# A change to a kernel

A Trainium2 kernel in raw Bass. Each change is traced through the code before it is run; then its result is given, and at the end why.

## The inputs

The reference program's inputs, by name, type and shape:

~~~text
x: float32 [32, 64, 1024]
itok_B_0_15: int32 [32]
itok_B_6_15: int32 [32]
L0_cond_W: float32 [1024, 1024]
L0_cond_lora_A: float32 [16, 1024, 16]
L0_cond_lora_B: float32 [16, 16, 1024]
L0_attn_A_log: float32 [1024, 16]
L0_attn_D: float32 [1024]
L0_attn_x_proj_w: float32 [64, 1024]
L0_attn_dt_proj_w: float32 [1024, 32]
L0_attn_dt_proj_b: float32 [1024]
L0_cond2_base_weight: float32 [1024, 1024]
L0_cond2_base_bias: float32 [1024]
L0_cond2_lora_A_w: float32 [32, 16, 1024]
L0_cond2_lora_B_w: float32 [32, 1024, 16]
L0_ffn_router_w: float32 [4, 1024]
L0_ffn_A: float32 [4, 16, 1024]
L0_ffn_B: float32 [4, 1024, 16]
~~~

## The kernel

This version passes the check below. Parts that the changes do not touch are left out, as marked.

~~~python
import concourse.bass as bass
from concourse import mybir
from contextlib import ExitStack
P = 128
BATCHES, STEPS, D = 32, 64, 1024
R = 16
GROUPS = 8
GB_ = BATCHES // GROUPS
T = GB_ * STEPS
TT = T // P
K = D // P
DTR = 32
E = 4
EM = E * R
HS = R // 2
UNIT = HS * P
UNITS = 4
QT = 32
NQ = T // QT
LAG = 3
NDA, NH, NHC, NDT = 2, 2, 4, 4
LORA2_SCALE = 16.0 / 16.0 ** 0.5
JOBS = {(j, u): [] for j in range(K) for u in range(UNITS)}
# ... lines 24 to 49 left out
LATE = {("dtz", i) for i in range(K + 2) if i != K} | {("Bst", 0)}
BANK, LAST_JOB = {}, {}
# ... lines 52 to 58 left out
OF_PREVIOUS = {"mid", "h2T", "mid2", "gate", "gm", "out"}
OF_NEXT = {"xT", "xr", "cond", "xproj", "Bst"}
def layer_kernel(nc, x, ids1, ids2, W, loraA, loraB, A_log, Dw, xproj_w, dtproj_w, dtproj_b,
                 W2, bias2, lora2A, lora2B, router_w, expA, expB, out):
    fp32, fr, i32 = mybir.dt.float32, mybir.dt.float32r, mybir.dt.int32
    ALU, ACT, AX = mybir.AluOpType, mybir.ActivationFunctionType, mybir.AxisListType
    DynSlice = bass.DynSlice
    ctx = ExitStack()
    with ctx:
        def sb(name, shape, dt=fp32):
            return ctx.enter_context(nc.sbuf_tensor(name, shape, dt))
        def sem(name):
            return ctx.enter_context(nc.semaphore(name))
# ... lines 72 to 74 left out
        own_rank = sb("own_rank", [P, TT, GB_ * R])
        use_hi = sb("use_hi", [P, 1])
        use_lo = sb("use_lo", [P, 1])
        before = sb("before", [P, E, E])
        idx = sb("idx", [1, 2, BATCHES], i32)
        Wsb = sb("Wsb", [P, K, D])
        negA = sb("negA", [P, K, R])
        Dsb = sb("Dsb", [P, K])
        xprojT = sb("xprojT", [P, K, 2 * DTR])
        dtprojT = sb("dtprojT", [DTR + 1, D])
        FT = sb("FT", [P, K, EM + E])
        G2 = sb("G2", [P, K, EM + E + GB_ * R])
        cF = sb("cF", [P, EM + E])
        bias_sb = sb("bias_sb", [P, K])
        expBT = sb("expBT", [EM, D])
        xin = sb("xin", [P, 4, TT, 2 * P])
        xT = sb("xT", [P, K, T])
        GA = sb("GA", [P, K, GB_ * R])
        GBA2 = sb("GBA2", [P, D])
        B2g = sb("B2g", [P, K, GB_ * R])
        FB = sb("FB", [P, EM + E])
        low = sb("low", [P, T])
        u = sb("u", [P, K, T])
        dtin = sb("dtin", [DTR + 1, T])
        BC = sb("BC", [2 * DTR, T])
        Bhl = sb("Bhl", [P, 2, NQ * R], fr)
        Bst = sb("Bst", [P, NQ * R], fr)
        Bd = sb("Bd", [P, NQ, R, QT], fr)
        Cb = sb("Cb", [P, UNITS, UNIT])
        x1 = sb("x1", [P, TT, D])
        x1T = sb("x1T", [P, K, T])
        h2m = sb("h2m", [P, TT, GB_ * R])
        mids = sb("mids", [P, TT, EM + E])
# ... lines 108 to 116 left out
        Du = sb("Du", [P, 4, T])
        parts = sb("parts", [P, 2, T], fr)
        stack = sb("stack", [P, 2, P // QT, TT, P], fr)
        dA = sb("dA", [P, NDA, GB_ * HS * STEPS])
        h = sb("h", [P, NH, UNIT])
        hC = sb("hC", [P, NHC, UNIT])
        xres = sb("xres", [P, 2, TT, P])
        W2c = [x1T[:, 0:4, :].rearrange("p k t -> p (k t)"), x1T[:, 4:8, :].rearrange("p k t -> p (k t)"),
               x1[:, 0, :], x1[:, 1, :]]
        G_n = h[0:EM + E, 1, :]
        hCf = hC[:, :, :].rearrange("p a c -> p (a c)")
        xproj_n = hCf[0:2 * DTR, 0:D]
        F_n = hCf[0:EM + E, D:2 * D]
        expB_n = hCf[:, 2 * D:2 * D + K * EM].rearrange("p (k m) -> p k m", k=K)
        dtproj_n = hCf[:, 2 * D + K * EM:2 * D + K * EM + K * DTR].rearrange("p (k m) -> p k m", k=K)
        dBx = [ctx.enter_context(nc.psum_tensor(f"dBx{i}", [P, UNIT], fp32)) for i in range(2)]
        yp = [ctx.enter_context(nc.psum_tensor(f"yp{i}", [P, 512], fp32)) for i in range(2)]
        jb = [ctx.enter_context(nc.psum_tensor(f"jb{i}", [P, 512], fp32)) for i in range(2)]
        parts_scratch = nc.dram_tensor("parts_scratch", [2, 2, QT, P // QT, T], fp32, kind="Internal").ap()
        c_scratch = nc.dram_tensor("c_scratch", [GROUPS, UNITS, UNIT], fp32, kind="Internal").ap()
        s_idx, s_W0, s_W1, s_par, s_setw, s_F = map(sem, ["idx_in", "W0_in", "W1_in", "params_in", "proj_in", "F_in"])
        s_W2 = [sem(f"W2c{i}_in") for i in range(4)]
        xin_in = [sem(f"xin{i}_in") for i in range(4)]
        ga_in, gb_in, a2_in, b2_in = map(sem, ["ga_in", "gb_in", "a2_in", "b2_in"])
        stack_in = [sem("stack0_in"), sem("stack1_in")]
        xres_in = [sem("xres0_in"), sem("xres1_in")]
        parts_out = sem("parts_out")
        cscr_out = sem("c_scratch_out")
        C_in = [sem(f"C{i}_in") for i in range(UNITS)]
        out_done = [sem("out0_done"), sem("out1_done")]
        s_cst, s_cstv, s_neg = map(sem, ["consts_made", "consts_made_dve", "negA_made"])
        set_full, set_taken, gt_full, gt_taken = map(sem, ["setup_full", "setup_taken", "gt_full", "gt_taken"])
        full, taken = {}, {}
        for _n in ["dtz", "x1T", "dtxT", "xT", "xr", "cond", "mid", "h2T", "gm", "out", "xproj", "Bst", "A2T", "FB"]:
            full[_n], taken[_n] = sem(_n + "_full"), sem(_n + "_taken")
        per_group = {"dtz": K, "x1T": K, "dtxT": K, "xT": 4, "cond": K, "out": 4, "A2T": 2}
        h2_raw, h2_masked, gated = sem("h2_raw"), sem("h2_masked"), sem("gated")
        sp_step, dtx_made, Du_made, hi_made = map(sem, ["softplus_step", "dtx_made", "Du_made", "hi_made"])
        bc_made, b_step, Bd_made = map(sem, ["bc_made", "b_step", "Bd_made"])
        gate_step, gate_exp = sem("gate_step"), sem("gate_exp")
        dA_made, dBx_full, h_made, hC_made, sum_done, x1_made = map(
            sem, ["dA_made", "dBx_full", "h_made", "hC_made", "sum_done", "x1_made"])
        pe_passed, sp_passed = sem("pe_passed"), sem("sp_passed")
        block = ctx.enter_context(nc.Block())
        def wait(eng, s, value):
            if not isinstance(value, int) or value > 0:
                eng.wait_ge(s, value)
        def wait_alone(eng, passed, *waits):
            for s, v in zip(waits[::2], waits[1::2]):
                wait(eng, s, v)
                eng.sem_inc(passed, 1)
        def nth(name, G, i):
            return per_group.get(name, 1) * G + i + 1
        def group_of(name, G):
            return G - 1 if name in OF_PREVIOUS else G + 1 if name in OF_NEXT else G
        def jobs_of(G, j, un):
            first, last = isinstance(G, int) and G == 0, isinstance(G, int) and G == GROUPS - 1
            for name, i in JOBS[j, un]:
                if first and (name in OF_PREVIOUS or (name == "x1T" and i < 0)):
                    continue
                if last and (name in OF_NEXT or (name in ("dtz", "dtxT") and i >= K)):
                    continue
                yield name, i, group_of(name, G)
        def groups(eng, body):
            body(0)
            with eng.Fori(1, GROUPS - 1) as G:
                body(G)
            body(GROUPS - 1)
        x_tok = x.rearrange("b s d -> (b s) d").rearrange("(g tt p) d -> g p tt d", tt=TT, p=P)
        out_tok = out.rearrange("b s d -> (b s) d").rearrange("(g tt p) d -> g p tt d", tt=TT, p=P)
        def of_group(ap, G):
            return ap[G] if isinstance(G, int) else ap[DynSlice(G, 1)].rearrange("o p tt d -> (o p) tt d")
        def load_x(eng, G, i):
            wait(eng, taken["xT"], 4 * (G - 1) + i + 1)
            eng.dma_start(xin[:, i, :, :], of_group(x_tok, G)[:, :, 2 * P * i:2 * P * (i + 1)]).then_inc(xin_in[i], 16)
        @block.sync
        def _(sp_e):
            def load_adapters(G, which, table, dst, s):
                for b in range(GB_):
                    v = sp_e.value_load(idx[0:1, which, DynSlice(G * GB_ + b, 1)], min_val=0, max_val=table.shape[0] - 1)
                    sp_e.dma_start(dst(b), table[DynSlice(v, 1)].rearrange(
                        "o (k p) r -> p (o k) r" if table.shape[1] == D else "o r d -> (o r) d",
                        **({"p": P} if table.shape[1] == D else {}))).then_inc(s, 16)
            def load_lora_a(G):
                wait_alone(sp_e, sp_passed, full["xr"], G)
                load_adapters(G, 0, loraA, lambda b: GA[:, :, R * b:R * (b + 1)], ga_in)
            def load_lora_b(G):
                wait_alone(sp_e, sp_passed, full["cond"], K * G)
                load_adapters(G, 0, loraB, lambda b: GBA2[R * b:R * (b + 1), :], gb_in)
            def load_lora2(G):
                wait_alone(sp_e, sp_passed, full["A2T"], 2 * G)
                load_adapters(G, 1, lora2A, lambda b: GBA2[64 + R * b:64 + R * (b + 1), :], a2_in)
                wait_alone(sp_e, sp_passed, full["FB"], G)
                load_adapters(G, 1, lora2B, lambda b: B2g[:, :, R * b:R * (b + 1)], b2_in)
            def put_stack(g, i):
                t, par = K * g + i, i % 2
                for hl, made in enumerate([hi_made, taken["dtxT"]]):
                    wait_alone(sp_e, sp_passed, made, t + 1, stack_in[par], 32 * (K // 2 * g + i // 2))
                    sp_e.dma_start(parts_scratch[par, hl].rearrange("p a t -> a p t"),
                                   parts[:, hl, :].bitcast(fp32)).then_inc(parts_out, 16)
                wait_alone(sp_e, sp_passed, parts_out, 32 * (t + 1), dBx_full, UNITS * (t - 1))
                for hl in range(2):
                    sp_e.dma_start(
                        stack[64 * hl:64 * (hl + 1), par, :, :, :].bitcast(fp32).rearrange("p a tt d -> p (a tt d)"),
                        parts_scratch[par, hl].rearrange("p a t -> p (a t)").unsqueeze(0).to_broadcast([2, QT, P // QT * T]))\
                        .then_inc(stack_in[par], 16)
            def load_xres(G, j, t):
                wait(sp_e, x1_made, t - 1)
                sp_e.dma_start(xres[:, j % 2, :, :], of_group(x_tok, G)[:, :, P * j:P * (j + 1)])\
                    .then_inc(xres_in[j % 2], 16)
            def put_c(G):
                wait(sp_e, bc_made, 3 * G + 3)
                dst = c_scratch[G] if isinstance(G, int) else c_scratch[DynSlice(G, 1)].rearrange("o a c -> (o a) c")
                for hh in range(2):
                    for p in range(2):
                        sp_e.dma_start(
                            dst[2 * hh + p].rearrange("(b n t) -> n b t", b=2, n=HS),
                            BC[48 + HS * hh:48 + HS * (hh + 1), p * P:(p + 1) * P].rearrange("n (b t) -> n b t", b=2))\
                            .then_inc(cscr_out, 16)
            def spread_c(G, un):
                if un == 0:
                    wait(sp_e, cscr_out, 64 * G + 64)
                wait(sp_e, hC_made, UNITS * K * G - UNITS + un + 1)
                src = c_scratch[G] if isinstance(G, int) else c_scratch[DynSlice(G, 1)].rearrange("o a c -> (o a) c")
                sp_e.dma_start(Cb[:, un, :], src[un:un + 1, :].to_broadcast([P, UNIT])).then_inc(C_in[un], 16)
            def store(G, i):
                wait_alone(sp_e, sp_passed, taken["out"], 4 * G + i + 1)
                tt, half = i // 2, i % 2
                sp_e.dma_start(of_group(out_tok, G)[:, tt, half * 512:(half + 1) * 512], obuf[:, i % 2, :])\
                    .then_inc(out_done[i % 2], 16)
            sp_e.dma_start(idx[0:1, 0, :], ids1.rearrange("(o n) -> o n", o=1)).then_inc(s_idx, 16)
            sp_e.dma_start(idx[0:1, 1, :], ids2.rearrange("(o n) -> o n", o=1)).then_inc(s_idx, 16)
            for i in range(4):
                load_x(sp_e, 0, i)
            sp_e.dma_start(xproj_n, xproj_w).then_inc(s_setw, 16)
            sp_e.dma_start(dtproj_n, dtproj_w.rearrange("(k p) r -> p k r", p=P)).then_inc(s_setw, 16)
            sp_e.dma_start(negA[:, :, :], A_log.rearrange("(k p) n -> p k n", p=P)).then_inc(s_par, 16)
            sp_e.dma_start(dtprojT[DTR:DTR + 1, :], dtproj_b.rearrange("(o n) -> o n", o=1)).then_inc(s_par, 16)
            for dst, src in ((Dsb, Dw), (bias_sb, bias2)):
                sp_e.dma_start(dst[:, :], src.rearrange("(k p) -> p k", p=P),
                               allow_slow_non_contiguous=True).then_inc(s_par, 16)
            sp_e.dma_start(F_n[0:EM, :], expA.rearrange("e r d -> (e r) d")).then_inc(s_F, 16)
            sp_e.dma_start(F_n[EM:EM + E, :], router_w).then_inc(s_F, 16)
            for e in range(E):
                sp_e.dma_start(expB_n[:, :, R * e:R * (e + 1)], expB[e].rearrange("(k p) r -> p k r", p=P))\
                    .then_inc(s_F, 16)
            for half in range(2):
                sp_e.dma_start(Wsb[:, :, half * 512:(half + 1) * 512],
                               W.rearrange("(k p) o -> p k o", p=P)[:, :, half * 512:(half + 1) * 512]).then_inc((s_W0, s_W1)[half], 16)
                if half == 0:
                    sp_e.wait_ge(s_idx, 32)
                    load_lora_a(0)
                    load_lora_b(0)
            for k in range(K):
                wait(sp_e, gt_full, k - 3)
                sp_e.dma_start(W2c[k % 4], W2[P * k:P * (k + 1), :]).then_inc(s_W2[k % 4], 16)
                if k == 3:
                    put_c(0)
            put_stack(0, 0)
            for un in range(UNITS):
                spread_c(0, un)
            def body(G):
                last = isinstance(G, int) and G == GROUPS - 1
                first = isinstance(G, int) and G == 0
                for j in range(K):
                    t = K * G + j
                    for un in range(UNITS):
                        if un == 0:
                            if j:
                                load_xres(G, j - 1, t - 1)
                            elif not first:
                                load_xres(G - 1, K - 1, t - 1)
                        if (j, un) == (0, 0) and not last:
# ... lines 290 to 314 left out
        def _(pool):
            made = 0
            def step(ins):
                nonlocal made
                made += 1
                ins.then_inc(s_cst, 1)
                pool.wait_ge(s_cst, made)
            def select(view, pattern, base, cm, op=ALU.not_equal, fill=1.0):
                step(pool.affine_select(out=view, in_=view, compare_op=op, fill=fill, base=base,
                                        pattern=pattern, channel_multiplier=cm))
            step(pool.memset(ident[:, :], 0.0))
            select(ident[:, :], [[-1, P]], 0, 1)
            step(pool.memset(own_batch[:, :], 1.0))
            v = own_batch[:, :].rearrange("p (b t) -> p b t", b=GB_)
            select(v, [[-R, GB_], [0, STEPS]], 0, 1, ALU.is_ge, 0.0)
            select(v, [[R, GB_], [0, STEPS]], R - 1, -1, ALU.is_ge, 0.0)
            step(pool.memset(own_rank[:, :, :], 0.0))
            for b in range(GB_):
                step(pool.memset(own_rank[STEPS * (b % 2):STEPS * (b % 2 + 1), b // 2, R * b:R * (b + 1)], 1.0))
            step(pool.memset(diag32[:, :], 0.0))
            for q in range(4):
                select(diag32[QT * q:QT * (q + 1), :], [[-1, QT]], 0, 1)
            step(pool.memset(before[:, :, :], 1.0))
            select(before[:, :, :], [[1, E], [-1, E]], 0, 0, ALU.is_gt, 0.0)
            for q in range(4):
                step(pool.memset(use_hi[QT * q:QT * (q + 1), :], float(q % 2 == 0)))
                step(pool.memset(use_lo[QT * q:QT * (q + 1), :], float(q % 2 == 1)))
            step(pool.memset(dtin[DTR:DTR + 1, :], 1.0))
            def make_dtx(t, i):
                pool.wait_ge(taken["dtz"], t + 1)
                wait(pool, full["dtxT"], t)
                pool.tensor_tensor(dtx[:, :], dt[:, i % NDT, :], u[:, i % K, :], ALU.mult).then_inc(dtx_made, 1)
            pool.wait_ge(taken["cond"], K)
            make_dtx(0, 0)
            make_dtx(1, 1)
            def body(G):
                for j in range(K):
                    for un in range(UNITS):
                        s = UNITS * (K * G + j) + un
                        pool.wait_ge(h_made, s + 1)
                        wait(pool, sum_done, s - NHC + 1)
                        if j == 0:
                            pool.wait_ge(C_in[un], 16 * G + 16)
                        pool.tensor_tensor(
                            hC[:, un % NHC, :].rearrange("p (n b t) -> p b n t", n=HS, b=2),
                            h[:, un % NH, :].rearrange("p (b n t) -> p b n t", n=HS, b=2),
                            Cb[:, un, :].rearrange("p (b n t) -> p b n t", n=HS, b=2), ALU.mult).then_inc(hC_made, 1)
                        for name, i, g in jobs_of(G, j, un - 1) if un else ():
                            if name == "dtz" and i != K:
                                make_dtx(K * g + i, i)
                        for name, i, g in jobs_of(G, j, un):
                            if (name, i) == ("dtz", K):
                                pool.wait_ge(taken["cond"], K * (g + 2))
                                make_dtx(K * g + i, i)
            groups(pool, body)
        @block.scalar
        def _(act):
            def softplus_parts(t, i, bank):
                act.wait_ge(full["dtz"], t + 1)
                wait(act, taken["dtz"], t)
                b = sp[:, :]
                act.activation(b, jb[bank][:, 0:T], ACT.Abs).then_inc(sp_step, 1)
                act.wait_ge(sp_step, 3 * t + 1)
                act.activation(b, b, ACT.Exp, scale=-1.0).then_inc(sp_step, 1)
                act.wait_ge(sp_step, 3 * t + 2)
                act.activation(b, b, ACT.Ln, bias=1.0).then_inc(sp_step, 1)
                wait(act, sum_done, UNITS * (t - 3))
                act.activation(Du[:, i % 4, :], u[:, i % K, :], ACT.Copy, scale=Dsb[:, i % K:i % K + 1]).then_inc(Du_made, 1)
            def decays(G, j, half, part):
                q = 2 * (K * G + j) + half
                if part == 0:
                    act.wait_ge(taken["dtz"], K * G + j + 1)
                    wait(act, h_made, 2 * (q - NDA) + 2)
                for n in range(4 * part, 4 * part + 4):
                    act.activation(
                        dA[:, half % NDA, :].rearrange("p (b n t) -> p b n t", b=GB_, n=HS)[:, :, n, 1:STEPS],
                        dt[:, j % NDT, :].rearrange("p (b t) -> p b t", b=GB_)[:, :, 1:STEPS],
                        ACT.Exp, scale=negA[:, j, HS * half + n:HS * half + n + 1]).then_inc(dA_made, 1)
            def job(name, i, g, bank):
                psum = jb[bank]
                if name == "dtz":
                    return softplus_parts(K * g + i, i, bank)
                if name in ("xr", "mid", "gate", "out"):
                    return
                if name == "mid2":
                    act.wait_ge(gate_step, GATE_STEPS * g + 2)
                    act.activation(gate[:, 1, :], gate[:, 0, :], ACT.Exp).then_inc(gate_exp, 1)
                    return
                act.wait_ge(full[name], nth(name, g, i))
                if name == "dtxT":
                    t = K * g + i
                    wait(act, parts_out, 32 * t)
                    act.activation(parts[:, 0, :], psum[:, 0:T], ACT.Copy).then_inc(hi_made, 1)
                elif name == "x1T":
                    act.activation(x1T[:, i % K, :], psum[:, 0:T], ACT.Copy).then_inc(taken[name], 1)
                elif name == "xT":
                    act.activation(xT[:, 2 * i:2 * i + 2, :].rearrange("p k t -> p (k t)"), psum[:, :], ACT.Copy)\
                        .then_inc(taken[name], 1)
                elif name == "cond":
                    wait(act, dtx_made, K * (g - 1) + i + 1)
                    wait(act, Du_made, K * (g - 1) + i + 1)
                    act.activation(u[:, i, :], psum[:, 0:T], ACT.Copy).then_inc(taken[name], 1)
                elif name == "xproj":
                    wait(act, cscr_out, 64 * g)
                    for s in out_done:
                        wait(act, s, 32 * (g - 1))
                    act.activation(dtin[0:DTR, :], psum[0:DTR, 0:T], ACT.Copy).then_inc(bc_made, 1)
                    act.activation(BC[DTR:2 * DTR, :], psum[DTR:2 * DTR, 0:T], ACT.Copy).then_inc(bc_made, 1)
                    act.activation(
                        B4[DTR:2 * DTR, :].rearrange("p (q a t) -> p q a t", q=NQ, a=4),
                        psum[DTR:2 * DTR, 0:T].rearrange("p (q t) -> p q t", q=NQ).unsqueeze(2)
                        .to_broadcast([DTR, NQ, 4, QT]), ACT.Copy).then_inc(bc_made, 1)
                elif name == "Bst":
                    act.activation(Bhl[:, 0, :], psum[:, 0:NQ * R], ACT.Copy).then_inc(b_step, 1)
                elif name == "A2T":
                    act.activation(G2[:, 4 * i:4 * i + 4, EM + E:], psum[:, 0:256].rearrange("p (k m) -> p k m", k=4),
                                   ACT.Copy).then_inc(taken[name], 1)
                elif name == "FB":
                    act.activation(FB[64:P, :], psum[64:P, 0:EM + E], ACT.Copy).then_inc(taken[name], 1)
                elif name == "h2T":
                    act.activation(low[64:P, :], psum[0:64, 0:T], ACT.Copy).then_inc(taken[name], 1)
                elif name == "gm":
                    act.activation(gm[:, :], psum[0:EM, 0:T], ACT.Copy).then_inc(taken[name], 1)
            act.add_instruction(mybir.InstLoadActFuncSet(name=nc.get_next_instruction_name(), act_func_set_id=LN_EXP_TABLES))
            act.wait_ge(s_par, 64)
            act.activation(negA[:, :, :], negA[:, :, :], ACT.Exp).then_inc(s_neg, 1)
            act.wait_ge(s_neg, 1)
            act.mul(negA[:, :, :], negA[:, :, :], -1.0).then_inc(s_neg, 1)
            act.wait_ge(s_neg, 2)
            act.wait_ge(s_cstv, 1)
            act.wait_ge(set_full, 1)
            act.activation(xprojT[:, :, :].rearrange("p k m -> p (k m)"), jb[0][:, :], ACT.Copy).then_inc(set_taken, 1)
            for i in range(2):
                act.wait_ge(set_full, 2 + i)
                act.activation(dtprojT[0:DTR, 512 * i:512 * (i + 1)], jb[1 - i][0:DTR, :], ACT.Copy).then_inc(set_taken, 1)
            for i in range(4):
                job("xT", i, 0, (i + 1) % 2)
            for i in range(2):
                act.wait_ge(set_full, 4 + i)
                act.activation(FT[:, 4 * i:4 * i + 4, :].rearrange("p k m -> p (k m)"), jb[1 - i][:, 0:4 * (EM + E)], ACT.Copy)\
                    .then_inc(set_taken, 1)
            for i in range(2):
                act.wait_ge(set_full, 6 + i)
                act.activation(expBT[:, 512 * i:512 * (i + 1)], jb[1 - i][0:EM, :], ACT.Copy).then_inc(set_taken, 1)
            for o in range(K):
                job("cond", o, 0, o % 2)
            job("xproj", 0, 0, 0)
            job("dtz", 0, 0, 1)
            job("Bst", 0, 0, 0)
# ... lines 464 to 468 left out
            for i in range(2):
                act.activation(G_n[:, 512 * i:512 * (i + 1)], yp[i][0:EM + E, :], ACT.Copy).then_inc(gt_taken, 1)
            for i in range(2):
                act.wait_ge(set_full, 8 + i)
                act.activation(G2[:, 4 * i:4 * i + 4, 0:EM + E], jb[i][:, 0:4 * (EM + E)].rearrange("p (k m) -> p k m", k=4),
                               ACT.Copy).then_inc(set_taken, 1)
            act.wait_ge(set_full, 10)
            act.activation(cF[:, :], jb[0][:, 0:EM + E], ACT.Copy).then_inc(set_taken, 1)
            def body(G):
                last = isinstance(G, int) and G == GROUPS - 1
# ... lines 479 to 497 left out
        def _(dve):
            def step_size(t, i, bank):
                dve.wait_ge(sp_step, 3 * t + 3)
                wait(dve, dA_made, R * (t - NDT + 1))
                dve.scalar_tensor_tensor(dt[:, i % NDT, :], jb[bank][:, 0:T], 0.0, sp[:, :], ALU.max, ALU.add)\
                    .then_inc(taken["dtz"], 1)
            def add_residual(G, j, t):
                dve.wait_ge(sum_done, UNITS * (t + 1))
                dve.wait_ge(xres_in[j % 2], 16 * (K // 2 * G + j // 2 + 1))
                if j == 0:
                    wait(dve, taken["out"], 4 * G)
                dve.tensor_tensor(x1[:, :, P * j:P * (j + 1)], yp[j % 2][:, 0:T].rearrange("p (tt d) -> p tt d", tt=TT),
                                  xres[:, j % 2, :, :], ALU.add).then_inc(x1_made, 1)
            def b_diagonals(G, un):
                dve.wait_ge(b_step, 4 * G + 4)
                half, p = un // 2, un % 2
                of = [P, NQ // 2, HS, QT]
                dve.tensor_tensor(
                    Bd[:, NQ // 2 * p:NQ // 2 * (p + 1), HS * half:HS * (half + 1), :],
                    Bst[:, :].bitcast(fp32).rearrange("p (q n) -> p q n", q=NQ)
                    [:, NQ // 2 * p:NQ // 2 * (p + 1), HS * half:HS * (half + 1)].unsqueeze(3).to_broadcast(of),
                    diag32[:, :].unsqueeze(1).unsqueeze(1).to_broadcast(of), ALU.mult).then_inc(Bd_made, 1)
            def te(i):
                return gate[:, i, :].rearrange("p (a e) -> p a e", a=TT)
            def ee(i):
                return beats[:, i, :].rearrange("p (a e f) -> p (a e) f", e=E, f=E)
            def gating(g, second):
                n = 6 if second else 0
                def link(ins):
                    nonlocal n
                    n += 1
                    ins.then_inc(gate_step, 1)
                    dve.wait_ge(gate_step, GATE_STEPS * g + n)
# ... lines 531 to 563 left out
            def job(name, i, g, bank):
                if name == "gate":
                    return gating(g, True)
                psum = jb[bank]
                if name == "dtz":
                    return step_size(K * g + i, i, bank)
                if name == "dtxT":
                    t = K * g + i
                    dve.wait_ge(hi_made, t + 1)
                    dve.tensor_tensor(parts[:, 1, :], psum[:, 0:T], parts[:, 0, :].bitcast(fp32), ALU.subtract)\
                        .then_inc(taken[name], 1)
                elif name == "xr":
                    dve.wait_ge(full[name], g + 1)
                    dve.tensor_tensor(low[0:64, :], psum[0:64, 0:T], own_batch[0:64, :], ALU.mult).then_inc(taken[name], 1)
                elif name == "Bst":
                    dve.wait_ge(b_step, 4 * g + 1)
                    dve.tensor_tensor(Bhl[:, 1, :], psum[:, 0:NQ * R], Bhl[:, 0, :].bitcast(fp32), ALU.subtract)\
                        .then_inc(b_step, 1)
                    dve.wait_ge(b_step, 4 * g + 2)
                    dve.tensor_scalar(Bst[:, :], Bhl[:, 0, :].bitcast(fp32), use_hi[:, :], None, ALU.mult).then_inc(b_step, 1)
                    dve.wait_ge(b_step, 4 * g + 3)
                    dve.scalar_tensor_tensor(Bst[:, :], Bhl[:, 1, :].bitcast(fp32), use_lo[:, :], Bst[:, :].bitcast(fp32),
                                             ALU.mult, ALU.add).then_inc(b_step, 1)
                elif name == "mid":
                    dve.wait_ge(h2_raw, g + 1)
                    dve.tensor_tensor(h2m[:, :, :], psum[:, 0:TT * G2W].rearrange("p (a c) -> p a c", a=TT)[:, :, EM + E:],
                                      own_rank[:, :, :], ALU.mult).then_inc(h2_masked, 1)
                elif name == "mid2":
                    dve.wait_ge(full["mid"], g + 1)
                    dve.tensor_tensor(mids[:, :, :], psum[:, 0:TT * G2W].rearrange("p (a c) -> p a c", a=TT)[:, :, 0:EM + E],
                                      cF[:, :].unsqueeze(1).to_broadcast([P, TT, EM + E]), ALU.add).then_inc(taken["mid"], 1)
                    dve.wait_ge(taken["mid"], g + 1)
                    gating(g, False)
                elif name == "out":
                    dve.wait_ge(full[name], 4 * g + i + 1)
                    if i >= 2:
                        wait(dve, out_done[i % 2], 16 * (2 * g + 1))
                    tt, half = i // 2, i % 2
                    dve.tensor_tensor(obuf[:, i % 2, :], psum[:, :], x1[:, tt, half * 512:(half + 1) * 512], ALU.add)\
                        .then_inc(taken[name], 1)
            for i in range(NDA):
                last = dve.memset(dA[:, i, :].rearrange("p (b n t) -> p (b n) t", b=GB_, n=HS)[:, :, 0:1], 0.0)
            last.then_inc(s_cstv, 1)
            dve.wait_ge(s_cst, CONSTS)
            job("xr", 0, 0, 1)
            job("dtz", 0, 0, 1)
            job("Bst", 0, 0, 0)
            for un in range(UNITS):
                b_diagonals(0, un)
            job("dtz", 1, 0, 1)
            job("dtxT", 0, 0, 0)
            def body(G):
                first, final = (isinstance(G, int) and G == g for g in (0, GROUPS - 1))
                for j in range(K):
                    t = K * G + j
                    for un in range(UNITS):
# ... lines 620 to 627 left out
                        dve.wait_ge(dA_made, R * t + HS * (half + 1))
                        wait(dve, hC_made, s - NH + 1)
                        dve.tensor_tensor_scan(h[:, un % NH, :], dA[:, half % NDA, UNIT * p:UNIT * (p + 1)], dBx[un % 2][:, :],
                                               0.0, ALU.mult, ALU.add).then_inc(h_made, 1)
                        if j == K - 1 and not final:
                            b_diagonals(G + 1, un)
                        for name, i, g in jobs_of(G, j, un - 1) if un else ():
                            if (name, i) in LATE:
                                job(name, i, g, BANK[name, i])
# ... lines 637 to 647 left out
        def _(pe):
            tenant = {}
            def mm(o, lhsT, rhs, start, stop, **kw):
                return pe.matmul(o, lhsT, rhs, start=start, stop=stop, **kw)
            def tr(o, in_, n, first=0):
                return pe.matmul(o, in_, ident[first:first + n, first:first + n], is_transpose=True, start=True, stop=True)
            def job(name, i, g, bank):
                operand = {"Bst": (bc_made, 3 * g + 3), "A2T": (a2_in, 64 * g + 64),
                           "h2T": (h2_masked, g + 1), "gm": (gated, g + 1)}.get(name, ())
                if name == "gate":
                    return
                if name == "mid2":
                    psum = jb[bank]
                    pe.wait_ge(taken["h2T"], g + 1)
                    pe.wait_ge(taken["FB"], g + 1)
                    for tt in range(TT):
                        last = mm(psum[:, G2W * tt:G2W * tt + EM + E], low[64:P, P * tt:P * (tt + 1)], FB[64:P, :],
                                  False, True, skip_group_check=True)
                    last.then_inc(full["mid"], 1)
                    return
                if operand:
                    wait_alone(pe, pe_passed, *tenant.get(bank, ()), *operand)
                elif bank in tenant:
                    wait(pe, *tenant[bank])
                tenant[bank] = (taken[name], nth(name, g, i))
                psum = jb[bank]
                if name == "dtz":
                    pe.wait_ge(bc_made, 3 * (g if i < K else g + 1) + 1)
                    last = mm(psum[:, 0:T], dtprojT[:, P * (i % K):P * (i % K + 1)], dtin[:, :], True, True)
                elif name == "dtxT":
                    pe.wait_ge(dtx_made, K * g + i + 1)
                    for tt in range(TT):
                        last = tr(psum[:, P * tt:P * (tt + 1)], dtx[:, P * tt:P * (tt + 1)], P)
                elif name == "x1T":
                    pe.wait_ge(x1_made, K * g + i + 1)
                    for tt in range(TT):
                        last = tr(psum[:, P * tt:P * (tt + 1)], x1[:, tt, P * (i % K):P * (i % K + 1)], P)
                elif name == "xT":
                    pe.wait_ge(xin_in[i], 16 * (g + 1))
                    for a in range(2):
                        for tt in range(TT):
                            c = (a * TT + tt) * P
                            last = tr(psum[:, c:c + P], xin[:, i, tt, P * a:P * (a + 1)], P)
                elif name == "xr":
                    pe.wait_ge(taken["xT"], 4 * g + 4)
                    pe.wait_ge(ga_in, 64 * g + 64)
                    for k in range(K):
                        last = mm(psum[0:64, 0:T], GA[:, k, :], xT[:, k, :], k == 0, k == K - 1)
                elif name == "cond":
                    for k in range(K):
                        mm(psum[:, 0:T], Wsb[:, k, P * i:P * (i + 1)], xT[:, k, :], k == 0, False)
                    if i == 0:
                        pe.wait_ge(taken["xr"], g + 1)
                        pe.wait_ge(gb_in, 64 * g + 64)
                    last = mm(psum[:, 0:T], GBA2[0:64, P * i:P * (i + 1)], low[0:64, :], False, True)
                elif name == "xproj":
                    pe.wait_ge(taken["cond"], K * g + K)
                    for k in range(K):
                        last = mm(psum[0:2 * DTR, 0:T], xprojT[:, k, :], u[:, k, :], k == 0, k == K - 1)
                    tenant[bank] = (bc_made, 3 * g + 3)
                elif name == "Bst":
                    for q in range(NQ):
                        last = pe.matmul(psum[:, R * q:R * (q + 1)], B4[DTR:DTR + R, P * q:P * (q + 1)],
                                         ident[DTR:DTR + R, DTR:DTR + R], is_transpose=True, start=True, stop=True)
                    tenant[bank] = (b_step, 4 * g + 2)
                elif name == "A2T":
                    for a in range(4):
                        k = 4 * i + a
                        last = tr(psum[:, 64 * a:64 * (a + 1)], GBA2[64:P, P * k:P * (k + 1)], 64, 64)
                elif name == "FB":
                    pe.wait_ge(b2_in, 64 * g + 64)
                    for k in range(K):
                        last = mm(psum[64:P, 0:EM + E], B2g[:, k, :], FT[:, k, :], k == 0, k == K - 1)
                elif name == "mid":
                    pe.wait_ge(taken["x1T"], K * g + K)
                    pe.wait_ge(taken["A2T"], 2 * g + 2)
# ... lines 724 to 728 left out
                    return
                elif name == "h2T":
                    for tt in range(TT):
                        last = tr(psum[0:64, P * tt:P * (tt + 1)], h2m[:, tt, :], P)
                elif name == "gm":
                    for tt in range(TT):
                        last = tr(psum[0:EM, P * tt:P * (tt + 1)], gmT[:, tt, :], P)
# ... lines 736 to 740 left out
            def b_times_dtx(G, j, un):
# ... lines 742 to 745 left out
                if j == 0:
                    pe.wait_ge(Bd_made, UNITS * G + un + 1)
                wait(pe, h_made, s - 1)
                for b in range(2):
                    for a in range(2):
# ... lines 751 to 756 left out
            def sum_states(G, j, un):
# ... lines 758 to 760 left out
                if un == 0:
                    wait(pe, x1_made, t - 1)
                y = yp[j % 2][:, P * p:P * (p + 1)]
                for n in range(HS):
# ... lines 765 to 771 left out
                last.then_inc(sum_done, 1)
            def set_up(bank, n):
                wait(pe, set_taken, n)
            pe.wait_ge(s_cst, CONSTS)
            pe.wait_ge(s_setw, 32)
# ... lines 777 to 779 left out
            for i in range(2):
                set_up(1 - i, i)
                for a in range(4):
                    last = tr(jb[1 - i][0:DTR, P * a:P * (a + 1)], dtproj_n[:, 4 * i + a, :], P)
                last.then_inc(set_full, 1)
            tenant[1], tenant[0] = (set_taken, 2), (set_taken, 3)
            for i in range(4):
                job("xT", i, 0, (i + 1) % 2)
            pe.wait_ge(s_F, 96)
            n = EM + E
            for i in range(2):
                wait(pe, taken["xT"], 3 + i)
                for a in range(4):
                    last = tr(jb[1 - i][:, n * a:n * (a + 1)], F_n[:, P * (4 * i + a):P * (4 * i + a + 1)], n)
                last.then_inc(set_full, 1)
            for i in range(2):
                set_up(1 - i, 4 + i)
                for a in range(4):
                    last = tr(jb[1 - i][0:EM, P * a:P * (a + 1)], expB_n[:, 4 * i + a, :], P)
                last.then_inc(set_full, 1)
            tenant[1], tenant[0] = (set_taken, 6), (set_taken, 7)
            job("xr", 0, 0, 1)
            pe.wait_ge(s_W0, 16)
            for o in range(K):
                if o == 4:
                    pe.wait_ge(s_W1, 16)
                job("cond", o, 0, o % 2)
            pe.wait_ge(s_par, 64)
            job("xproj", 0, 0, 0)
            def times_W2(k):
                pe.wait_ge(s_W2[k % 4], 16 * (k // 4 + 1))
                for c in range(2):
                    last = mm(yp[c][0:n, :], FT[:, k, :], W2c[k % 4][:, 512 * c:512 * (c + 1)], k == 0, k == K - 1)
                last.then_inc(gt_full, 1)
            times_W2(0)
            job("dtz", 0, 0, 1)
            times_W2(1)
            job("Bst", 0, 0, 0)
# ... lines 818 to 824 left out
            for i in range(2):
                for a in range(4):
                    last = tr(jb[i][:, n * a:n * (a + 1)], G_n[:, P * (4 * i + a):P * (4 * i + a + 1)], n)
                last.then_inc(set_full, 1)
            wait(pe, set_taken, 8)
            for k in range(K):
                last = mm(jb[0][:, 0:n], bias_sb[:, k:k + 1].to_broadcast([P, P]), FT[:, k, :], k == 0, k == K - 1)
            last.then_inc(set_full, 1)
            pe.wait_ge(set_taken, 10)
            def body(G):
                first = isinstance(G, int) and G == 0
# ... lines 836 to 850 left out
            G = GROUPS - 1
# ... lines 852 to 861 left out
LN_EXP_TABLES = 6
GATE_STEPS = 10
DECAYS_FIRST = (1, 2, 3)
G2W = EM + E + GB_ * R
CONSTS = 26
_INS = ['x', 'itok_B_0_15', 'itok_B_6_15', 'L0_cond_W', 'L0_cond_lora_A', 'L0_cond_lora_B', 'L0_attn_A_log', 'L0_attn_D',
        'L0_attn_x_proj_w', 'L0_attn_dt_proj_w', 'L0_attn_dt_proj_b', 'L0_cond2_base_weight', 'L0_cond2_base_bias',
        'L0_cond2_lora_A_w', 'L0_cond2_lora_B_w', 'L0_ffn_router_w', 'L0_ffn_A', 'L0_ffn_B']
def kernel(**inputs):
# ... lines 871 to 876 left out
    for name in _INS:
        a = _np.ascontiguousarray(inputs[name])
        arrays[f"in_{name}"] = a
        args.append(nc.dram_tensor(f"in_{name}", a.shape, _mybir.dt.from_np(a.dtype), kind="ExternalInput").ap())
    o = nc.dram_tensor("out_0", (BATCHES, STEPS, D), _mybir.dt.float32, kind="ExternalOutput").ap()
# ... lines 882 to 885 left out
~~~

## The check

Each version is built for the chip and then run in the instruction-level simulator with its race detector on. The run must end, and the outputs must be finite and agree with the reference within bounds. A version can fail by a data race, a semaphore race, a deadlock, NaN or inf, wrong values, a read of memory that it has not written, or a refusal by the build. The simulator fills memory that was never written with NaN and refuses most reads of bytes that still belong to an earlier tile. The race detector takes semaphore waits and drains, with what follows from them, as order. Queue order serves between TensorE's matmuls and transposes, except in the row-tile case below; on another engine it does not order a compute instruction's write after an earlier compute instruction's read, whatever the distance. It also counts as data races, when nothing orders them, two engines on one PSUM bank and 32-partition quadrant, reads included; two matmuls from different row tiles of one tiling mode into one bank and quadrant; and two Pool instructions in which different Q7 cores both read or both write the same 16 partitions, the cores being counted from each operand's start partition. A wait on an engine's compute instruction covers its earlier compute instructions. Most reads of SBUF or PSUM bytes last written under another tensor's name are refused, padding included.

## Change 1, to the kernel above

~~~diff
--- before.py
+++ after.py
@@ -81,7 +81,7 @@
         negA = sb("negA", [P, K, R])
         Dsb = sb("Dsb", [P, K])
         xprojT = sb("xprojT", [P, K, 2 * DTR])
-        dtprojT = sb("dtprojT", [DTR + 1, D])
+        dtprojT = sb("dtprojT", [3 * DTR + 2, D], fr)
         FT = sb("FT", [P, K, EM + E])
         G2 = sb("G2", [P, K, EM + E + GB_ * R])
         cF = sb("cF", [P, EM + E])
@@ -95,7 +95,7 @@
         FB = sb("FB", [P, EM + E])
         low = sb("low", [P, T])
         u = sb("u", [P, K, T])
-        dtin = sb("dtin", [DTR + 1, T])
+        dtin = sb("dtin", [3 * DTR + 2, T], fr)
         BC = sb("BC", [2 * DTR, T])
         Bhl = sb("Bhl", [P, 2, NQ * R], fr)
         Bst = sb("Bst", [P, NQ * R], fr)
@@ -123,6 +123,8 @@
         xres = sb("xres", [P, 2, TT, P])
         W2c = [x1T[:, 0:4, :].rearrange("p k t -> p (k t)"), x1T[:, 4:8, :].rearrange("p k t -> p (k t)"),
                x1[:, 0, :], x1[:, 1, :]]
+        b_raw = h[0:1, 0, :]
+        b_part = [stack[0:1, i, :, :, :].rearrange("p a tt d -> p (a tt d)") for i in range(2)]
         G_n = h[0:EM + E, 1, :]
         hCf = hC[:, :, :].rearrange("p a c -> p (a c)")
         xproj_n = hCf[0:2 * DTR, 0:D]
@@ -141,6 +143,7 @@
         stack_in = [sem("stack0_in"), sem("stack1_in")]
         xres_in = [sem("xres0_in"), sem("xres1_in")]
         parts_out = sem("parts_out")
+        s_bias, b_split, w_hi, dtin_hi, dtin_lo = map(sem, ["bias_in", "bias_split", "w_hi", "dtin_hi", "dtin_lo"])
         cscr_out = sem("c_scratch_out")
         C_in = [sem(f"C{i}_in") for i in range(UNITS)]
         out_done = [sem("out0_done"), sem("out1_done")]
@@ -251,7 +254,7 @@
             sp_e.dma_start(xproj_n, xproj_w).then_inc(s_setw, 16)
             sp_e.dma_start(dtproj_n, dtproj_w.rearrange("(k p) r -> p k r", p=P)).then_inc(s_setw, 16)
             sp_e.dma_start(negA[:, :, :], A_log.rearrange("(k p) n -> p k n", p=P)).then_inc(s_par, 16)
-            sp_e.dma_start(dtprojT[DTR:DTR + 1, :], dtproj_b.rearrange("(o n) -> o n", o=1)).then_inc(s_par, 16)
+            sp_e.dma_start(b_raw, dtproj_b.rearrange("(o n) -> o n", o=1)).then_inc(s_par, 16)
             for dst, src in ((Dsb, Dw), (bias_sb, bias2)):
                 sp_e.dma_start(dst[:, :], src.rearrange("(k p) -> p k", p=P),
                                allow_slow_non_contiguous=True).then_inc(s_par, 16)
@@ -267,6 +270,9 @@
                     sp_e.wait_ge(s_idx, 32)
                     load_lora_a(0)
                     load_lora_b(0)
+            sp_e.wait_ge(b_split, 2)
+            for i in range(2):
+                sp_e.dma_start(dtprojT[3 * DTR + i:3 * DTR + i + 1, :].bitcast(fp32), b_part[i].bitcast(fp32)).then_inc(s_bias, 16)
             for k in range(K):
                 wait(sp_e, gt_full, k - 3)
                 sp_e.dma_start(W2c[k % 4], W2[P * k:P * (k + 1), :]).then_inc(s_W2[k % 4], 16)
@@ -339,7 +345,7 @@
             for q in range(4):
                 step(pool.memset(use_hi[QT * q:QT * (q + 1), :], float(q % 2 == 0)))
                 step(pool.memset(use_lo[QT * q:QT * (q + 1), :], float(q % 2 == 1)))
-            step(pool.memset(dtin[DTR:DTR + 1, :], 1.0))
+            step(pool.memset(dtin[3 * DTR:, :].bitcast(fp32), 1.0))
             def make_dtx(t, i):
                 pool.wait_ge(taken["dtz"], t + 1)
                 wait(pool, full["dtxT"], t)
@@ -418,7 +424,9 @@
                     wait(act, cscr_out, 64 * g)
                     for s in out_done:
                         wait(act, s, 32 * (g - 1))
-                    act.activation(dtin[0:DTR, :], psum[0:DTR, 0:T], ACT.Copy).then_inc(bc_made, 1)
+                    act.activation(dtin[0:DTR, :], psum[0:DTR, 0:T], ACT.Copy).then_inc(dtin_hi, 1)
+                    act.wait_ge(dtin_hi, g + 1)
+                    act.activation(dtin[DTR:2 * DTR, :], dtin[0:DTR, :].bitcast(fp32), ACT.Copy).then_inc(bc_made, 1)
                     act.activation(BC[DTR:2 * DTR, :], psum[DTR:2 * DTR, 0:T], ACT.Copy).then_inc(bc_made, 1)
                     act.activation(
                         B4[DTR:2 * DTR, :].rearrange("p (q a t) -> p q a t", q=NQ, a=4),
@@ -437,6 +445,7 @@
                     act.activation(gm[:, :], psum[0:EM, 0:T], ACT.Copy).then_inc(taken[name], 1)
             act.add_instruction(mybir.InstLoadActFuncSet(name=nc.get_next_instruction_name(), act_func_set_id=LN_EXP_TABLES))
             act.wait_ge(s_par, 64)
+            act.activation(b_part[0], b_raw, ACT.Copy).then_inc(b_split, 1)
             act.activation(negA[:, :, :], negA[:, :, :], ACT.Exp).then_inc(s_neg, 1)
             act.wait_ge(s_neg, 1)
             act.mul(negA[:, :, :], negA[:, :, :], -1.0).then_inc(s_neg, 1)
@@ -446,7 +455,10 @@
             act.activation(xprojT[:, :, :].rearrange("p k m -> p (k m)"), jb[0][:, :], ACT.Copy).then_inc(set_taken, 1)
             for i in range(2):
                 act.wait_ge(set_full, 2 + i)
-                act.activation(dtprojT[0:DTR, 512 * i:512 * (i + 1)], jb[1 - i][0:DTR, :], ACT.Copy).then_inc(set_taken, 1)
+                c = slice(512 * i, 512 * (i + 1))
+                act.activation(dtprojT[0:DTR, c], jb[1 - i][0:DTR, :], ACT.Copy).then_inc(w_hi, 1)
+                act.wait_ge(w_hi, 2 * i + 1)
+                act.activation(dtprojT[2 * DTR:3 * DTR, c], dtprojT[0:DTR, c].bitcast(fp32), ACT.Copy).then_inc(w_hi, 1)
             for i in range(4):
                 job("xT", i, 0, (i + 1) % 2)
             for i in range(2):
@@ -575,6 +587,10 @@
                 elif name == "xr":
                     dve.wait_ge(full[name], g + 1)
                     dve.tensor_tensor(low[0:64, :], psum[0:64, 0:T], own_batch[0:64, :], ALU.mult).then_inc(taken[name], 1)
+                elif name == "xproj":
+                    dve.wait_ge(dtin_hi, g + 1)
+                    dve.tensor_tensor(dtin[2 * DTR:3 * DTR, :], psum[0:DTR, 0:T], dtin[0:DTR, :].bitcast(fp32), ALU.subtract)\
+                        .then_inc(dtin_lo, 1)
                 elif name == "Bst":
                     dve.wait_ge(b_step, 4 * g + 1)
                     dve.tensor_tensor(Bhl[:, 1, :], psum[:, 0:NQ * R], Bhl[:, 0, :].bitcast(fp32), ALU.subtract)\
@@ -605,7 +621,15 @@
                 last = dve.memset(dA[:, i, :].rearrange("p (b n t) -> p (b n) t", b=GB_, n=HS)[:, :, 0:1], 0.0)
             last.then_inc(s_cstv, 1)
             dve.wait_ge(s_cst, CONSTS)
+            dve.wait_ge(b_split, 1)
+            dve.tensor_tensor(b_part[1], b_raw, b_part[0].bitcast(fp32), ALU.subtract).then_inc(b_split, 1)
+            for i in range(2):
+                c = slice(512 * i, 512 * (i + 1))
+                dve.wait_ge(w_hi, 2 * i + 1)
+                dve.tensor_tensor(dtprojT[DTR:2 * DTR, c], jb[1 - i][0:DTR, :], dtprojT[0:DTR, c].bitcast(fp32), ALU.subtract)\
+                    .then_inc(set_taken, 1)
             job("xr", 0, 0, 1)
+            job("xproj", 0, 0, 0)
             job("dtz", 0, 0, 1)
             job("Bst", 0, 0, 0)
             for un in range(UNITS):
@@ -668,11 +692,13 @@
                 if operand:
                     wait_alone(pe, pe_passed, *tenant.get(bank, ()), *operand)
                 elif bank in tenant:
-                    wait(pe, *tenant[bank])
+                    for s, v in zip(tenant[bank][::2], tenant[bank][1::2]):
+                        wait(pe, s, v)
                 tenant[bank] = (taken[name], nth(name, g, i))
                 psum = jb[bank]
                 if name == "dtz":
                     pe.wait_ge(bc_made, 3 * (g if i < K else g + 1) + 1)
+                    pe.wait_ge(dtin_lo, (g if i < K else g + 1) + 1)
                     last = mm(psum[:, 0:T], dtprojT[:, P * (i % K):P * (i % K + 1)], dtin[:, :], True, True)
                 elif name == "dtxT":
                     pe.wait_ge(dtx_made, K * g + i + 1)
@@ -704,7 +730,7 @@
                     pe.wait_ge(taken["cond"], K * g + K)
                     for k in range(K):
                         last = mm(psum[0:2 * DTR, 0:T], xprojT[:, k, :], u[:, k, :], k == 0, k == K - 1)
-                    tenant[bank] = (bc_made, 3 * g + 3)
+                    tenant[bank] = (bc_made, 3 * g + 3, dtin_lo, g + 1)
                 elif name == "Bst":
                     for q in range(NQ):
                         last = pe.matmul(psum[:, R * q:R * (q + 1)], B4[DTR:DTR + R, P * q:P * (q + 1)],
@@ -805,6 +831,7 @@
                     pe.wait_ge(s_W1, 16)
                 job("cond", o, 0, o % 2)
             pe.wait_ge(s_par, 64)
+            pe.wait_ge(s_bias, 32)
             job("xproj", 0, 0, 0)
             def times_W2(k):
                 pe.wait_ge(s_W2[k % 4], 16 * (k // 4 + 1))
~~~

### Trace

1. Hunks in order.
- `dtprojT` becomes [98, 1024] float32r and `dtin` [98, 256] float32r; partition counts grow, bytes per partition do not.
- New views `b_raw = h[0:1, 0, :]` ([1, 1024]) and `b_part[i]` on `stack[0:1, i]` (4·2·128 = 1024 elements, float32r).
- New semaphores `s_bias, b_split, w_hi, dtin_hi, dtin_lo`.
- SP: the bias goes to `b_raw` (still `s_par`); after `b_split` ≥ 2, two DMAs copy `b_part` to `dtprojT` rows 96, 97 (`s_bias`).
- Pool: memset of ones moves to `dtin[96:98]`, still one step, so `CONSTS = 26` holds.
- ACT "xproj": hi copy incs `dtin_hi`; a second copy into `dtin[32:64]` incs `bc_made`.
- ACT set-up: `b_part[0]` copy; `dtprojT` copies inc `w_hi` instead of `set_taken`.
- DVE: new "xproj" job reading `psum[0:DTR]`; bias low part; weight low part incs `set_taken`; prologue call `job("xproj", 0, 0, 0)`.
- PE: tenant waits take pairs; "dtz" waits `dtin_lo`; xproj tenant adds `dtin_lo`; wait on `s_bias` ≥ 32.

2. Arithmetic. `dtprojT` rows: 0-31 W_hi, 32-63 W_lo, 64-95 W_hi, 96-97 b_hi, b_lo. `dtin` rows: 0-31 x_hi, 32-63 x_hi, 64-95 x_lo, 96-97 ones. The contraction over 98 rows gives W_hi·x_hi + W_lo·x_hi + W_hi·x_lo + b. Only W_lo·x_lo is dropped, a second-order term. Every row of both operands has a writer.

3. Bias chain. ACT waits `s_par` ≥ 64 (four DMAs: negA, b_raw, Dsb, bias_sb), copies to `b_part[0]`, `b_split` = 1. DVE waits 1, reads `b_raw` and `b_part[0]`, both starting at partition 0, `b_split` = 2. SP waits 2 and issues the row copies. PE waits `s_bias` ≥ 32 before "xproj". Does anything overwrite the borrowed bytes early? `stack` is next written in `put_stack(0, 0)` after `hi_made` ≥ 1, which follows "dtxT", "dtz", and so PE's `s_bias` wait. `h[:, 0, :]` is next written by the DVE scan, after waits that follow `b_split` = 2 through the same chain; `G_n` is `h[:, 1, :]`, other bytes. Cycle? SP issues the `s_par` DMAs before its `b_split` wait; DVE's earlier wait is `s_cst`, which Pool makes alone. No cycle.

4. Weight split in set-up. i = 0: ACT waits `set_full` ≥ 2, reads `jb[1][0:32]`, `w_hi` = 1, waits 1, copies SBUF to SBUF, `w_hi` = 2. DVE waits `w_hi` ≥ 1, reads `jb[1][0:32]`; ACT's concurrent copy touches only SBUF. `set_taken` goes to 2. i = 1: ACT reads `jb[0]`, `w_hi` = 3, then 4; DVE waits 3, reads `jb[0]`, `set_taken` = 3. Do ACT's next PSUM reads overlap DVE's? They are "xT" jobs: i = 0 on bank 1 waits `full["xT"]`, and PE waits `tenant[1] = (set_taken, 2)` first; i = 1 on bank 0 waits `(set_taken, 3)`. Value 2 needs ACT's first inc plus DVE's first: DVE's inc follows `w_hi` ≥ 1, which covers ACT's earlier xprojT copy; ACT's next `set_taken` inc needs `set_full` ≥ 4, after `taken["xT"]` ≥ 3. Counts 1, 2, 3 therefore have one source each, and the total stays 10. PE's read of rows 64-95 is covered by the later wait on `bc_made`, an ACT instruction. Closed.

5. Operand legality. The DVE subtractions have one PSUM input and one SBUF input, both from partition 0; outputs start at 32 and 64. ACT copies shift 0→32 and 0→64 over 32 partitions. Pool's memset starts at partition 96. The dtz matmul has both operands float32r, output `psum[:, 0:T]`, 256 columns within a bank. The bias DMAs use `.bitcast(fp32)` on both sides, so no cast is asked of SP's queue, which the Trainium skill's page "DMA: Bandwidth & Descriptors" reserves for GpSimd. Whether the build accepts a float32r operand written through an fp32 view: the Trainium skill does not say; a refusal stays possible and unproven.

6. The "xproj" job, g = 0, bank 0. PE writes `psum[0:64, 0:256]`, quadrants 0 and 1 of `jb[0]`. ACT order:
 a. read `psum[0:32]`, inc `dtin_hi` → 1;
 b. wait 1, copy `dtin[0:32]` → `dtin[32:64]`, `bc_made` 1;
 c. read `psum[32:64]` → `BC`, `bc_made` 2;
 d. read `psum[32:64]` → `B4`, `bc_made` 3.
DVE waits `dtin_hi` ≥ 1 and reads `psum[0:32]`. Can that collide with c and d? Same bank, but DVE is on quadrant 0 and ACT on quadrant 1. The Trainium skill's page "PSUM — Partial Sum Buffer" states that different quadrants of one bank may be accessed together, and the check counts by bank and quadrant. No conflict. Bank reuse: the new tenant waits both `bc_made` ≥ 3 and `dtin_lo` ≥ 1; "Bst" on bank 0 takes it via `wait_alone(... *tenant.get(bank, ()), *operand)`, which pairs four tenant items correctly.

7. dtz waits. Prologue i = 0: `bc_made` ≥ 1, `dtin_lo` ≥ 1. In group G, i ≥ K: `dtin_lo` ≥ G + 2, made by xproj with g = G + 1 (`OF_NEXT`), inc number g + 1. Last: G = 6, i = 8 waits 8; xproj runs for g = 0..7, eight incs. The last group skips both. Counts match provided DVE's body dispatches "xproj"; those lines and `JOBS` are left out.

8. Overwrites of `dtin` in later groups. ACT step a for g = 1 follows `full["xproj"]`, a PE instruction; the dtz jobs i ≤ 7 of group 0 must precede it on PE, and a wait on a PE instruction covers earlier ones. Rows 32-95 inherit that order via `dtin_hi`. Does ACT's write of `dtin[0:32]` (g + 1) follow DVE's read (g)? DVE's read incs `dtin_lo`, PE waits on it in dtz, then xproj g + 1, then ACT's wait: ordered. ACT's own read b of g incs `bc_made`, which PE waits for likewise.

9. Deadlock from the new DVE wait. Prologue: DVE "xr" → PE cond → ACT cond → PE xproj → ACT a → DVE xproj → PE dtz → DVE dtz. Linear. In the body DVE blocks on `dtin_hi` at xproj's slot; ACT's a waits `cscr_out` ≥ 64g and `out_done` ≥ 32(g − 1). For g = G + 1 that is 32G, the stores of group G − 1, whose "out" jobs DVE runs during group G. If those came later on DVE than xproj's slot the queue would hang; however DVE's "Bst" job already depends on the same ACT job, and `cond` of the next group precedes xproj. The exact slots are in left-out lines. Likewise, ACT's lag on decays: DVE stalls before later scans, while ACT's `decays` wait on `h_made`; the order within a slot is not printed, and xproj is not in `LATE`.

10. Semaphores `dtin_hi`, `dtin_lo`: one inc per group from one engine, waits at g + 1. No ambiguity.

11. Weighing. No printed line shows a certain fault. Possible ones: a build refusal over float32r producers (step 5), a hang in the unseen slot order (step 9). The riskiest new access is DVE's read of `psum[0:DTR, 0:T]` beside ACT's reads of the same bank; it is closed by `dve.wait_ge(dtin_hi, g + 1)`, the quadrant split, and `tenant[bank] = (bc_made, 3 * g + 3, dtin_lo, g + 1)`. The forecast is a pass.

Verdict before the run: it passes the check (chance of passing: 62 in 100).

### Result

The version passed the check.

## Why change 1 passed

A near version failed with a data race:

~~~text
PsumBankConflict: PSUM bank conflict (core 0): DVE READ(jb0) and the earlier Activation READ(jb0) both use PSUM bank 6, partitions 0-31, and nothing orders them: the earlier instruction is Activation instruction #26 and engine DVE is only synchronized with Activation instructions through #25.
Prior Instruction I-2169 : ACT Activation out=[dt.float32r@dtin_set+8192:[[256, 32], [1, 256]]] in=[dt.float32@jb0_set:[[512, 32], [1, 256]], 0, 1, 0] func=ActivationFunctionType.Copy  update:S[bc_made]++1
[cut]
~~~

From that version to this one:

~~~diff
--- before.py
+++ after.py
@@ -426,5 +426,6 @@
                         wait(act, s, 32 * (g - 1))
                     act.activation(dtin[0:DTR, :], psum[0:DTR, 0:T], ACT.Copy).then_inc(dtin_hi, 1)
-                    act.activation(dtin[DTR:2 * DTR, :], psum[0:DTR, 0:T], ACT.Copy).then_inc(bc_made, 1)
+                    act.wait_ge(dtin_hi, g + 1)
+                    act.activation(dtin[DTR:2 * DTR, :], dtin[0:DTR, :].bitcast(fp32), ACT.Copy).then_inc(bc_made, 1)
                     act.activation(BC[DTR:2 * DTR, :], psum[DTR:2 * DTR, 0:T], ACT.Copy).then_inc(bc_made, 1)
                     act.activation(
@@ -455,6 +456,8 @@
             for i in range(2):
                 act.wait_ge(set_full, 2 + i)
-                for row in (0, 2 * DTR):
-                    act.activation(dtprojT[row:row + DTR, 512 * i:512 * (i + 1)], jb[1 - i][0:DTR, :], ACT.Copy).then_inc(w_hi, 1)
+                c = slice(512 * i, 512 * (i + 1))
+                act.activation(dtprojT[0:DTR, c], jb[1 - i][0:DTR, :], ACT.Copy).then_inc(w_hi, 1)
+                act.wait_ge(w_hi, 2 * i + 1)
+                act.activation(dtprojT[2 * DTR:3 * DTR, c], dtprojT[0:DTR, c].bitcast(fp32), ACT.Copy).then_inc(w_hi, 1)
             for i in range(4):
                 job("xT", i, 0, (i + 1) % 2)
@@ -623,5 +626,5 @@
             for i in range(2):
                 c = slice(512 * i, 512 * (i + 1))
-                dve.wait_ge(w_hi, 2 * i + 2)
+                dve.wait_ge(w_hi, 2 * i + 1)
                 dve.tensor_tensor(dtprojT[DTR:2 * DTR, c], jb[1 - i][0:DTR, :], dtprojT[0:DTR, c].bitcast(fp32), ALU.subtract)\
                     .then_inc(set_taken, 1)
~~~

The riskiest place is the "xproj" job, where DVE now reads `psum[0:DTR, 0:T]` while ACT still has reads of that bank to make. The rule comes from the check: two engines on one PSUM bank and 32-partition quadrant, reads included, race unless ordered. The Trainium skill's page "PSUM — Partial Sum Buffer" agrees: a ScalarE read beside a VectorE read in one bank and quadrant raises `PSUM_COLLISION`, while different quadrants run clean.

Here ACT reads partitions 0-31 once, in the copy that increments `dtin_hi`, and `dve.wait_ge(dtin_hi, g + 1)` orders DVE after it. The second copy takes `dtin[0:DTR, :].bitcast(fp32)` from SBUF behind `act.wait_ge(dtin_hi, g + 1)`. The `BC` and `B4` copies read `psum[DTR:2 * DTR, 0:T]`, partitions 32-63.

The near version filled `dtin[DTR:2 * DTR, :]` from `psum[0:DTR, 0:T]` again, after the increment that DVE waits for. The message names that copy: I-2169, output offset 8192 = 32 rows × 256, `update:S[bc_made]++1`, Activation instruction #26, with DVE synchronized only through #25. The DVE reader is cut from the message; it is likely the new subtraction. The passing kernel before the change had no DVE read in this job, so ACT was the only reader of the bank there.

The trace in hindsight. One sentence of step 5 is too wide: the bias subtraction into `b_part[1]` takes two SBUF inputs, `b_raw` and `b_part[0]`, and writes partition 0, so only the other two DVE subtractions fit its description. Step 3 had already given both bias inputs a start at partition 0, so nothing follows from the slip. Step 6 decided it: ACT's one read of `psum[0:32]` precedes `dtin_hi`, the second copy reads SBUF, and the later reads sit in quadrant 1. The result settles two open doubts: the build accepts the float32r operands written through fp32 views (step 5), and the body neither hangs nor lacks `dtin_lo` increments (steps 7, 9). Steps 7, 8 and 9 rested on left-out lines: `JOBS`, the slot order and DVE's dispatch of "xproj". Step 3's chain through "dtxT" also passes through left-out PE lines. The simulator's pass settles nothing about the chip.

To carry over. When a second engine is added as a reader of a PSUM result, list every read the first engine makes of that bank by 32-partition quadrant, and check that waits or drains, with what follows from them, order the new read against each one in the shared quadrant; a wait on a semaphore that comes from the first engine's last read of that quadrant, or from a later compute instruction of that engine, does so.
